# A change to a kernel

A Trainium2 kernel in raw Bass. Each change is traced through the code before it is run; then its result is given, and at the end why.

## The inputs

From the reference program:

~~~python
kernel_name = 'mk_gnn_preln_d4_gnn_r32_41b06c'
~~~

The reference program's inputs, by name, type and shape:

~~~text
x: float32 [3125, 96]
src: int32 [103125]
dst: int32 [103125]
edge_attr_64: float32 [103125, 64]
edge_weight: float32 [103125]
L1_gnn_W_e: float32 [256, 96]
L1_gnn_b_e: float32 [96]
L1_gnn_W_n: float32 [256, 96]
L1_gnn_b_n: float32 [96]
L2_gnn_W1: float32 [96, 96]
L2_gnn_b1: float32 [96]
L2_gnn_W2: float32 [96, 96]
L2_gnn_b2: float32 [96]
L2_gnn_gn1_w: float32 [96]
L2_gnn_gn1_b: float32 [96]
L2_gnn_gn1_a: float32 [96]
L2_gnn_gn2_w: float32 [96]
L2_gnn_gn2_b: float32 [96]
L2_gnn_gn2_a: float32 [96]
L3_gnn_W1: float32 [96, 96]
L3_gnn_b1: float32 [96]
L3_gnn_W2: float32 [96, 96]
L3_gnn_b2: float32 [96]
~~~

## The kernel

This version passes the check below. Parts that the changes do not touch are left out, as marked.

~~~python
from contextlib import ExitStack
import concourse.bass as bass
from concourse import mybir
F32, F16, BF16 = mybir.dt.float32, mybir.dt.float16, mybir.dt.bfloat16
I32, I16 = mybir.dt.int32, mybir.dt.int16
ALU = mybir.AluOpType
ACT = mybir.ActivationFunctionType
AX = mybir.AxisListType
P = 128
N, D, E, DE = 3125, 96, 103125, 64
NT = -(-N // P)
NP = NT * P
# ... lines 13 to 15 left out
WIN = 8
NW = NP // WIN
WPT = P // WIN
WC = WIN * NT
CH = 4
FEW = CH - 1
GW = 4
NG = NW // GW
GT = 2 * (GW - 1) + CH
FRONT = 2 * (GW - 1)
SE = 6
NS = 135
LONG = 4
NL = -(-NS // LONG)
TS = NS * SE
TAIL = -(-E // P) - (NS - 1) * SE
QW = 32
NO_NODE = 4000
H0 = 450
TCLAMP = -(-E // P)
ETC = TCLAMP + 16
ETB = TCLAMP + CH
ETK = FRONT + TCLAMP + GT + 2
# ... lines 39 to 42 left out
PARTS = 3
# ... lines 44 to 47 left out
RING = 5
EVAC0 = 7
TG = ((0, 7), (7, 13), (13, 19), (19, 25))
# ... lines 51 to 55 left out
SQ = 3
SPARE = range(13, 18)
class Scope:
    def __init__(self, nc, ctx, stage):
        self.nc, self.ctx, self.stage = nc, ctx, stage
    def sb(self, name, shape, dt):
        return self.ctx.enter_context(self.nc.sbuf_tensor(f"{self.stage}_{name}", shape, dt))
    def ps(self, name, shape, dt=F32):
        return self.ctx.enter_context(self.nc.psum_tensor(f"{self.stage}_{name}", shape, dt))
# ... lines 65 to 73 left out
def edge_ranges(nc, src_cols, dst_cols, dst_rows, w_cols, tab_d, tabs_d, base_d, row_d, pair_d, key, smod, weight, unscale, CT):
    with ExitStack() as ctx:
# ... lines 76 to 84 left out
        ident = m.sb("ident", [P, P], F32)
# ... lines 86 to 114 left out
        s_made = m.sem("constants_made")
# ... lines 116 to 131 left out
        def _(sp):
# ... lines 133 to 135 left out
            sp.wait_ge(s_made, 5)
# ... lines 137 to 147 left out
        def _(pool):
            small = dict(allow_small_or_imprecise_dtypes=True)
            nc.gpsimd.iota(colno[:, :], pattern=[[1, P]], base=0, channel_multiplier=0, **small).then_inc(s_made, 1)
            nc.gpsimd.iota(rowno[:, :], pattern=[[0, P]], base=0, channel_multiplier=1, **small).then_inc(s_made, 1)
            nc.gpsimd.memset(key[:, :], NOCOL).then_inc(s_made, 1)
            nc.gpsimd.memset(smod[:, :], 0.0).then_inc(s_made, 1)
            nc.gpsimd.memset(weight[:, :], 0.0).then_inc(s_made, 1)
            nc.gpsimd.iota(up[:, :], pattern=[[1, ET]], base=1, channel_multiplier=0, **small).then_inc(s_made, 1)
            nc.gpsimd.iota(down[:, :], pattern=[[-1, ET]], base=ET, channel_multiplier=0, **small).then_inc(s_made, 1)
            nc.gpsimd.iota(low[:, :], pattern=[[WIN, GW]], base=0, channel_multiplier=GW * WIN, **small).then_inc(s_made, 1)
            nc.gpsimd.iota(high[:, :], pattern=[[WIN, GW]], base=WIN, channel_multiplier=GW * WIN, **small).then_inc(s_made, 1)
            nc.gpsimd.iota(shift[:, :], pattern=[[2, GW]], base=0, channel_multiplier=0, **small).then_inc(s_made, 1)
            pool.wait_ge(s_part, 1)
            nc.gpsimd.tensor_tensor(rest, weight[:, :], pair[:, 1, :, 0], ALU.subtract).then_inc(s_rest, 1)
        @block.scalar
        def _(act):
            def twice(a, column):
                nc.scalar.activation(pair[:, a, :, :], column.unsqueeze(2).to_broadcast([P, ETK, 2]), ACT.Copy).then_inc(s_part, 1)
# ... lines 166 to 174 left out
        def _(pe):
# ... lines 176 to 182 left out
            pe.transpose(wide[0:1, 0:P], largest[:, :], ident[:, :]).then_inc(s_wide, 1)
# ... lines 184 to 186 left out
        def _(dve):
            do = Chain(dve, s_v)
            dve.wait_ge(s_made, 2)
            do(nc.vector.tensor_tensor(ident[:, :], rowno[:, :], colno[:, :], ALU.is_equal))
# ... lines 191 to 193 left out
            nc.vector.tensor_tensor(spread[:, 0, :, :], ident[:, :].unsqueeze(1).to_broadcast([P, EG, P]),
                                    least[:, :].unsqueeze(2).to_broadcast([P, EG, P]), ALU.mult).then_inc(s_diag, 1)
            do(nc.vector.tensor_reduce(most[:, :], rowsI[:, :, :], AX.X, ALU.max))
            do(nc.vector.tensor_scalar(most[:, :], most[:, :], float(N - 1), None, ALU.min))
            nc.vector.tensor_tensor(spread[:, 1, :, :], ident[:, :].unsqueeze(1).to_broadcast([P, EG, P]),
                                    most[:, :].unsqueeze(2).to_broadcast([P, EG, P]), ALU.mult).then_inc(s_diag, 1)
# ... lines 200 to 206 left out
            dve.wait_ge(s_made, 4)
            do(nc.vector.tensor_scalar(tileI, srcI[:, :], 7, None, ALU.logical_shift_right))
            do(nc.vector.tensor_scalar(srcI[:, :], srcI[:, :], P - 1, None, ALU.bitwise_and))
            do(nc.vector.scalar_tensor_tensor(key[:, edges], dstI[:, :], float(NT), tileI, ALU.mult, ALU.add))
            do(nc.vector.tensor_scalar(key[:, edges], key[:, edges], 0.5, None, ALU.mult))
# ... lines 212 to 224 left out
            dve.wait_ge(s_made, 10)
# ... lines 226 to 236 left out
            do(nc.vector.scalar_tensor_tensor(begin[:, :], r1[:, :], -1.0, shift[:, :], ALU.mult, ALU.subtract))
# ... lines 238 to 242 left out
            do(nc.vector.tensor_tensor(begin[:, :], group[:, 1:GW + 1], shift[:, :], ALU.subtract))
            do(nc.vector.tensor_reduce(group[:, GW + 1:], begin[:, :], AX.X, ALU.max))
            do(nc.vector.scalar_tensor_tensor(begin[:, 0:1], group[:, GW + 1:], float(-FEW), group[:, 0:1],
                                              ALU.add, ALU.is_gt))
            do(nc.vector.scalar_tensor_tensor(group[:, GW + 1:], group[:, GW + 1:], float(-CH), group[:, 0:1],
# ... lines 248 to 255 left out
            do(nc.vector.scalar_tensor_tensor(top[:, :], top[:, :], float(N - 1), base[:, :], ALU.min, ALU.subtract))
# ... lines 257 to 259 left out
            whole, odd = NS // LONG, NS % LONG
            for row, add, of in ((0, 0.0, base), (1, 1.0, spanI)):
                nc.vector.tensor_scalar(stepI[:, 0:whole, row, :], of[:, 0:whole * LONG].rearrange("p (e i) -> p e i", i=LONG),
                                        add, None, ALU.add).then_inc(s_tables, 1)
                nc.vector.tensor_scalar(stepI[:, whole, row, 0:odd], of[:, whole * LONG:],
                                        add, None, ALU.add).then_inc(s_tables, 1)
def build_matrices(nc, tab_d, pair_d, key, smod, weight, unscale, CT, indeg, spare, C_d, W_d):
    NCOL = 3
    HALF = WC // 2
    with ExitStack() as ctx:
        m = Scope(nc, ctx, "build")
        tab = m.sb("tab", [1, NG + 1, GW + 2], I16)
        colsM = m.sb("colsM", [P, HALF, 2], F16)
        colsS = m.sb("colsS", [P, P // 2, 2], F16)
# ... lines 274 to 293 stand in the diff
        s_ready = m.sem("identity_made")
        s_taken = m.sem("waits_taken")
        s_tab = m.sem("table_loaded")
        s_cols = m.sem("target_columns_made")
        s_sw = m.sem("source_columns_loaded")
        s_hot = m.sem("source_onehots")
        s_made = m.sem("target_onehots")
        s_built = m.sem("window_built")
        s_evac = m.sem("window_out")
        s_xstep = m.sem("more_columns_made")
# ... lines 304 to 307 left out
        s_cst = [m.sem(f"C_stored{b}") for b in range(2)]
        s_wst = [m.sem(f"W_stored{r}") for r in range(4)]
        block = ctx.enter_context(nc.Block())
        def group_range(eng, regs, g):
            eng.load(regs, tab[0:1, bass.ds(g, 1), :])
            why = "edge_ranges clamps the tables"
            first = nc.s_assert_within(eng.snap(regs[0]), 0, FRONT + TCLAMP, skip_runtime_bounds_check_because=why)
            ends = [nc.s_assert_within(eng.snap(regs[1 + i]), 1, FRONT + TCLAMP + 1,
                                       skip_runtime_bounds_check_because=why) for i in range(GW)]
            return first, ends
        def group_over(eng, reg, g):
            eng.load([reg], tab[0:1, bass.ds(g, 1), GW + 1:GW + 2])
            return nc.s_assert_within(eng.snap(reg), 0, 2, skip_runtime_bounds_check_because="two flags")
        @block.gpsimd
        def _(pool):
            small = dict(allow_small_or_imprecise_dtypes=True)
            nc.gpsimd.iota(colsM[:, :, :].rearrange("p a b -> p (a b)"), pattern=[[1, WC]], base=0,
                           channel_multiplier=0, **small).then_inc(s_const, 1)
            nc.gpsimd.iota(colsS[:, :, :].rearrange("p a b -> p (a b)"), pattern=[[1, P]], base=0,
                           channel_multiplier=0, **small).then_inc(s_const, 1)
            nc.gpsimd.iota(rowh, pattern=[[0, P]], base=0, channel_multiplier=1, **small).then_inc(s_const, 1)
            nc.gpsimd.iota(bases[:, 1, :], pattern=[[HALF, GW]], base=-GW * HALF, channel_multiplier=0,
                           **small).then_inc(s_const, 1)
            nc.gpsimd.memset(stride[:, :], float(GW * HALF)).then_inc(s_const, 1)
            pool.wait_ge(s_const, 5)
            pool.wait_ge(s_tab, 16)
            reg = pool.alloc_register("pool_bound")
            def columns(b, g):
                pool.load([reg], tab[0:1, bass.ds(g, 1), 0:1])
# ... lines 337 to 349 stand in the diff
                        key[:, bass.ds(t + 2 * odd, 2 * CH)].rearrange("p (i c) -> p i c", c=CH).unsqueeze(3).to_broadcast([P, 2, CH, 2]),
                        at.unsqueeze(2).unsqueeze(3).to_broadcast([P, 2, CH, 2]), ALU.subtract).then_inc(s_cols, 1)
                pool.wait_ge(s_cols, n + 3)
                pool.sem_inc(s_taken, 1)
            with pool.Fori(0, NG // 2) as pair:
                columns(0, pair * 2)
                columns(1, pair * 2 + 1)
            columns(0, NG)
        @block.sync
        def _(sp):
            sp.dma_start(tab[:, :, :], tab_d[0:NG + 1, :].rearrange("(o q) b -> o q b", o=1)).then_inc(s_tab, 16)
            reg = sp.alloc_register("sp_bound")
            def columns(b, g):
                sp.load([reg], tab[0:1, bass.ds(g, 1), 0:1])
                t = nc.s_assert_within(sp.snap(reg), 0, FRONT + TCLAMP,
                                       skip_runtime_bounds_check_because="edge_ranges clamps the tables")
                sp.dma_start(sw[:, b, :, :, :].rearrange("p a t z -> p a (t z)"),
                             pair_d[:, :, bass.ds(t * 2, 2 * GT)]).then_inc(s_sw, 16)
            def store(j, b):
                for u in range(WPT):
# ... lines 370 to 376 stand in the diff
                            columns(u // GW % 2, g + 2)
                    sp.wait_ge(s_evac, j * (2 * WPT) + 2 * u + 2 + EVAC0)
# ... lines 379 to 385 stand in the diff
            columns(1, 1)
            with sp.Fori(0, NT // 2) as pair:
                store(pair * 2, 0)
                store(pair * 2 + 1, 1)
            store(NT - 1, 0)
            for b in range(2):
                sp.wait_ge(s_cst[b], 16 * (NT // 2 + 1 - b) + 1)
            for r in range(4):
                sp.wait_ge(s_wst[r], 16 * (NW // 4) + 1)
        @block.vector
        def _(dve):
            dve.wait_ge(s_const, 5)
            nc.vector.tensor_tensor(ident[:, :], rowh, colsS[:, :, :].rearrange("p a b -> p (a b)"), ALU.is_equal).then_inc(s_ready, 1)
            nc.vector.tensor_scalar(colsM[:, :, :], colsM[:, :, :], 0.5, None, ALU.mult).then_inc(s_ready, 1)
            dve.wait_ge(s_ready, 2)
            dve.wait_ge(s_tab, 16)
            regs = [dve.alloc_register(f"dve_bound{r}") for r in range(GW + 2)]
            over = dve.alloc_register("dve_over")
            more = dve.alloc_register("dve_more")
            dve.reg_mov(more, 0)
# ... lines 406 to 439 stand in the diff
                dve.wait_ge(s_xstep, n + 3)
                nc.vector.tensor_tensor(Mx[:, :], colsM[:, :, :].rearrange("p a b -> p (a b)"),
                                        kx[:, :].to_broadcast([P, WC]), ALU.is_equal).then_inc(s_xstep, 1)
                nc.vector.tensor_tensor(restx[:, 0:1], weight[:, bass.ds(t, 1)], wx[:, 0:1], ALU.subtract).then_inc(s_xstep, 1)
                dve.wait_ge(s_xstep, n + 5)
                nc.vector.tensor_copy(wx[:, 1:2], restx[:, 0:1]).then_inc(s_xstep, 1)
                dve.wait_ge(s_xstep, n + 6)
# ... lines 447 to 477 stand in the diff
            for b in range(2):
                pe.sem_inc(s_cst[b], 1)
            for r in range(4):
                pe.sem_inc(s_wst[r], 1)
            pe.wait_ge(s_tab, 16)
            pe.wait_ge(s_ready, 2)
            regs = [pe.alloc_register(f"pe_bound{r}") for r in range(GW + 2)]
            over = pe.alloc_register("pe_over")
            more = pe.alloc_register("pe_more")
            pe.reg_mov(more, 0)
            def products(b, i, tiles):
                for u in tiles:
# ... lines 490 to 496 stand in the diff
            def more_products(i):
                for part in range(PARTS):
                    out = win[:, i, 0:WC] if part == 0 else win[:, i, WC:2 * WC]
                    mm = pe.matmul(out, Sx[:, part, :], Mx[:, :], start=False, stop=False, skip_group_check=True)
                return mm
            def turn(j, b):
                pe.wait_ge(s_ct, j * len(TG) + len(TG))
# ... lines 504 to 519 stand in the diff
                        with pe.If(past > 1):
                            first, ends = group_range(pe, regs, g)
                            with pe.If(ends[i] > first + (2 * i + CH)):
                                with pe.Fori(first + (2 * i + CH), ends[i], 1):
                                    pe.reg_add(more, more, 1)
                                    pe.wait_ge(s_xmade, pe.snap(more))
                                    more_products(i).then_inc(s_xused, 1)
                        products(q % 2, i, range(FEW - 1, FEW)).then_inc(s_built, 1)
                        if before and q == 0 and i == 1:
                            turn(j - 1, 1 - b)
            node_tile(0, 0, False)
            with pe.Fori(0, NT // 4) as four:
                for u in range(4):
                    node_tile(four * 4 + 1 + u, (1 + u) % 2, True)
            turn(NT - 1, 0)
        @block.scalar
        def _(act):
            act.preload_act_table(ACT.Copy)
            def turned(j, g):
                first, end = TG[g]
                act.wait_ge(s_tp, j * len(TG) + g + 1)
                nc.scalar.activation(CT[:, bass.ds(j, 1), first * P:end * P],
                                     tp[:, g, 0:end - first, :].rearrange("p k d -> p (k d)").unsqueeze(1), ACT.Copy,
                                     accum_out=indeg[:, bass.ds(j * len(TG) + g, 1)]).then_inc(s_ct, 1)
# ... lines 544 to 551 stand in the diff
                    nc.scalar.activation(Wwin[:, u % 4, :], win[:, u % 4, WC:2 * WC], ACT.Copy,
                                         scale=unscale[:, :]).then_inc(s_evac, 1)
                    if before and u in (3, 5, 7, 9):
                        turned(j - 1, (u - 3) // 2)
            act.wait_ge(s_ready, 2)
            node_tile(0, 0, False)
            with act.Fori(0, NT // 2) as pair:
                node_tile(pair * 2 + 1, 1, True)
                node_tile(pair * 2 + 2, 0, True)
            for g in range(len(TG)):
                turned(NT - 1, g)
def layernorm_relu(nc, do, act_do, x, out, stat, scratch, eps=LN_EPS):
# ... lines 564 to 566 left out
    do(nc.vector.tensor_tensor(out, x, mean.unsqueeze(2).to_broadcast([P, NT, D]), ALU.subtract))
# ... lines 568 to 572 left out
    do(nc.vector.scalar_tensor_tensor(out, out, 0.0, rstd.unsqueeze(2).to_broadcast([P, NT, D]), ALU.max, ALU.mult))
def propagate(nc, x_in, x, CT, indeg, src_cols, We, be, Wn, bn, ident, first, P_d, Q_d):
# ... lines 575 to 578 left out
    with ExitStack() as ctx:
# ... lines 580 to 582 left out
        U = m.sb("U", [P, 2, NT, 2, D], F16)
        one = m.sb("one", [P, 1], F16)
# ... lines 585 to 601 left out
        tp = m.ps("tp", [P, 512])
        deg = tp
# ... lines 604 to 630 left out
        def _(sp):
            sp.dma_start(x[:, :, :], x_in.rearrange("(k p) f -> p k f", p=P)).then_inc(s_x, 16)
            for i, (w, b) in enumerate(((We, be), (Wn, bn))):
                sp.dma_start(Wt[:, 0, i * D:(i + 1) * D], w[0:D, :]).then_inc(s_w, 16)
                sp.dma_start(Wt[:, 1, i * D:(i + 1) * D], w[D:2 * D, :]).then_inc(s_w, 16)
                sp.dma_start(bias[:, i * D:(i + 1) * D],
                             b.rearrange("(o f) -> o f", o=1).to_broadcast([P, D])).then_inc(s_w, 16)
            sp.dma_start(first[:, :], src_cols[:, 0:SE]).then_inc(s_w, 16)
# ... lines 639 to 649 left out
        def _(pool):
            small = dict(allow_small_or_imprecise_dtypes=True)
            nc.gpsimd.iota(ident[:, :], pattern=[[1, P]], base=0, channel_multiplier=0, **small).then_inc(s_c, 1)
            nc.gpsimd.iota(rowno[:, :], pattern=[[0, 1]], base=0, channel_multiplier=1, **small).then_inc(s_c, 1)
        @block.vector
        def _(dve):
# ... lines 656 to 663 left out
            do(nc.vector.tensor_scalar(ident[:, :], ident[:, :], rowno[:, :], None, ALU.is_equal))
# ... lines 665 to 676 left out
            do(nc.vector.tensor_tensor(g[:, :, :], h[:, :, :], gd[:, :].unsqueeze(2).to_broadcast([P, NT, D]), ALU.mult))
# ... lines 678 to 680 left out
            do(nc.vector.tensor_tensor(h[:, :, :], h[:, :, :], U[:, 0, :, 0, :], ALU.subtract))
# ... lines 682 to 687 left out
            def moments(q):
# ... lines 689 to 692 left out
                do(nc.vector.tensor_tensor(g[:, t, :], x[:, t, :], mean[:, t].unsqueeze(2).to_broadcast([P, 5, D]), ALU.subtract))
# ... lines 694 to 697 left out
            def normal(q):
# ... lines 699 to 701 left out
                do(nc.vector.scalar_tensor_tensor(g[:, t, :], g[:, t, :], 0.0, rstd[:, t].unsqueeze(2).to_broadcast([P, 5, D]),
# ... lines 703 to 731 left out
            def step(nxt, at, n):
                for k in range(NT):
# ... lines 734 to 737 left out
                    nc.vector.tensor_tensor(d[:, k % RING, :], v[:, k % RING, :], U[:, nxt, k, 0, :], ALU.subtract).then_inc(s_d, 1)
# ... lines 739 to 744 left out
        def _(act):
# ... lines 746 to 758 left out
            def last_step():
                for k in range(STEPS):
# ... lines 761 to 765 left out
                    if 0 <= t < NT:
                        act.wait_ge(s_tp, t + 1)
                        nc.scalar.activation(hT[:, t % 2, :], tp[0:D, 0:P], ACT.Copy).then_inc(s_hT, 1)
# ... lines 769 to 792 left out
        def _(pe):
# ... lines 794 to 796 left out
            for k in range(NT):
                for t in range(NT):
                    mm = pe.matmul(deg[:, k:k + 1], CT[:, t, k * P:(k + 1) * P], one[:, :],
                                   start=(t == 0), stop=(t == NT - 1))
            mm.then_inc(s_deg, 1)
            def node_tile(cur, k, n):
                pe.wait_ge(s_lo, n + k + 1)
                pe.wait_ge(s_s, n + k + 1)
                for t in range(NT):
                    if k == 0:
                        pe.wait_ge(s_u, n + t + 1)
                    mm = pe.matmul(acc[:, k % RING, 0:2 * D], CT[:, t, k * P:(k + 1) * P],
                                   U[:, cur, t, :, :].rearrange("p a f -> p (a f)"),
                                   start=(t == 0), stop=(t == NT - 1))
                mm.then_inc(s_acc, 1)
# ... lines 812 to 814 left out
            def last_step(cur):
                for k in range(NT + PROD):
# ... lines 817 to 819 left out
                    if 0 <= t < NT:
# ... lines 821 to 823 left out
                        pe.transpose(tp[0:D, 0:P], g[:, t, :], ident[:, :]).then_inc(s_tp, 1)
# ... lines 825 to 838 left out
def gated_edges(nc, src_cols, dst_cols, w_cols, attr, We, Wn, tabs_d, base_d, row_d, P_d, Q_d, ident, first_srcs, x, wdeg):
    D2 = 2 * D
    DK = DE + QW
    DG = D + 2
    with ExitStack() as ctx:
        m = Scope(nc, ctx, "layer1")
        aggT = m.sb("aggT", [DG, NP], F32)
# ... lines 846 to 854 left out
        strides = m.sb("strides", [P, NP // QW + 1], F32)
# ... lines 856 to 869 left out
        G = m.sb("G", [P, 2, SE, DG], F32)
# ... lines 871 to 883 left out
        s_taken = m.sem("waits_taken")
# ... lines 885 to 910 left out
        def step_ranges(eng, reg):
            return nc.s_assert_within(eng.snap(reg), 1, NP // QW, skip_runtime_bounds_check_because=why)
        def four_steps(eng, bases, counts, turn):
            eng.load(bases + counts, tab[0:1, bass.ds(turn, 1), :])
        def keep_three(eng, past, regs):
            for a, b in zip(past, regs[LONG - 3:]):
# ... lines 917 to 919 left out
        def past(b, v):
            return nc.s_assert_within(b + v * QW, 0, N - 1, skip_runtime_bounds_check_because=why)
        @block.sync
        def _(sp):
            bases = [sp.alloc_register(f"sp_base{r}") for r in range(LONG)]
# ... lines 925 to 938 left out
            def loads(j, s):
                two = slice(2 * j, 2 * j + 2)
                edges = bass.ds(s * (SE * P), 2 * SE * P)
                sp.wait_ge(s_z, s + 2)
                sp.sem_inc(s_taken, 1)
                sp.dma_start(rows[DE:DK, two, :].rearrange("p i e -> p (i e)"),
                             row_d[:, edges].to_broadcast([QW, 2 * SE * P])).then_inc(s_pair[j], 16)
                sp.dma_start(left[0:DE, two, :].rearrange("p i e -> p (i e)"), attr[:, edges]).then_inc(s_pair[j], 16)
                for i in range(2 * j, 2 * j + 2):
                    sp.dma_start(right[DE:DK, i, :], Q_d[bass.ds(step_base(sp, bases[i]), QW), :]).then_inc(s_pair[j], 16)
            def more_loads(base, count):
                b = step_base(sp, base)
                n = step_ranges(sp, count)
                with sp.If(n > 1):
                    with sp.Fori(1, n, 1) as v:
                        sp.wait_ge(s_xz, sp.snap(more) + 1)
                        sp.sem_inc(s_taken, 1)
                        sp.reg_add(more, more, 1)
                        sp.dma_start(rightx[DE:DK, :], Q_d[bass.ds(past(b, v), QW), :]).then_inc(s_xQ, 16)
            four_steps(sp, bases, counts, 0)
            loads(0, 0)
            with sp.Fori(0, NL - 1) as four:
                loads(1, four * LONG + 2)
                for i in range(2):
                    more_loads(bases[i], counts[i])
# ... lines 964 to 974 left out
        def _(pool):
# ... lines 976 to 978 left out
            nc.gpsimd.iota(strides[:, :], pattern=[[QW, NP // QW + 1]], base=0, channel_multiplier=0, **small).then_inc(s_c, 1)
            for s in range(NS):
# ... lines 981 to 985 left out
                for u in range(tiles(s)):
                    at_u = first_srcs[:, u:u + 1] if s == 0 else srcs[:, s * SE + u:s * SE + u + 1]
                    nc.gpsimd.indirect_dma_start(
                        R[:, i, u, :], None, P_d,
                        bass.IndirectOffsetOnAxis(ap=at_u, axis=0)).then_inc(s_R[i], 16)
        @block.vector
        def _(dve):
            do = Chain(dve, s_v)
            bases = [dve.alloc_register(f"dve_base{r}") for r in range(LONG)]
# ... lines 995 to 1001 left out
            def turned(i, s, turn):
                if i % 2 == 0:
                    dve.wait_ge(s_pair[i // 2], turn * 64 + 64)
                nc.vector.tensor_scalar(left[DE:DK, i, :], rows[DE:DK, i, :], offs[DE:DK, bass.ds(s, 1)], None,
                                        ALU.is_equal).then_inc(s_hT, 1)
            def more_turned(i, s, count):
                n = step_ranges(dve, count)
                with dve.If(n > 1):
                    with dve.Fori(1, n, 1) as v:
# ... lines 1011 to 1015 left out
                        nc.vector.tensor_scalar(leftx[DE:DK, :], rows[DE:DK, i, :], offx[DE:DK, :], None,
                                                ALU.is_equal).then_inc(s_xT, 1)
                    dve.wait_ge(s_xz, dve.snap(more_t) + 1)
                    dve.sem_inc(s_taken, 1)
            def onehots(h, s):
                nc.vector.tensor_copy(G[:, h, :, D:D + 1], ew[:, bass.ds(s * SE, SE)].unsqueeze(2))
                nc.vector.tensor_tensor(hot[:, h, :, :], slots[:, :].unsqueeze(1).to_broadcast([P, SE, QW]),
                                        near[:, bass.ds(s * SE, SE)].unsqueeze(2).to_broadcast([P, SE, QW]),
                                        ALU.is_equal)
# ... lines 1025 to 1029 left out
            def logs(h, i, s):
# ... lines 1031 to 1034 left out
                nc.vector.scalar_tensor_tensor(z[:, h, 0:n, 0:D], R[:, i, 0:n, 0:D], 0.0, y[:, h, 0:n, 0:D],
                                               ALU.min, ALU.subtract).then_inc(s_ms, 1)
# ... lines 1037 to 1044 left out
            def accumulate(h, s, base, count):
# ... lines 1046 to 1051 left out
                first = (s + 2) * SE
                if not isinstance(s, int):
                    first = nc.s_assert_within(first, 0, TS + SE,
                                               skip_runtime_bounds_check_because="one range before the first step")
                with dve.If(n > 1):
                    with dve.Fori(1, n, 1) as v:
                        dve.reg_add(more_a, more_a, 1)
                        nc.vector.tensor_tensor(nearx[:, :], near[:, bass.ds(first, SE)],
                                                strides[:, bass.ds(v, 1)].to_broadcast([P, SE]), ALU.subtract).then_inc(s_xnear, 1)
                        dve.wait_ge(s_xnear, dve.snap(more_a))
                        nc.vector.tensor_tensor(hotx[:, :, :], slots[:, :].unsqueeze(1).to_broadcast([P, SE, QW]),
                                                nearx[:, :].unsqueeze(2).to_broadcast([P, SE, QW]),
                                                ALU.is_equal).then_inc(s_xhot, 1)
# ... lines 1065 to 1068 left out
                        dve.sem_inc(s_taken, 1)
# ... lines 1070 to 1168 left out
        def _(pe):
# ... lines 1170 to 1176 left out
            bases = [pe.alloc_register(f"pe_base{r}") for r in range(LONG)]
# ... lines 1178 to 1188 left out
            def sums(i, s, turn, count):
# ... lines 1190 to 1200 left out
                with pe.If(n > 1):
                    with pe.Fori(1, n, 1):
# ... lines 1203 to 1205 left out
                        for u in range(last + 1):
                            mm = pe.matmul(out[u], leftx[:, u * P:(u + 1) * P], rightx[:, :], start=False, stop=False,
                                           skip_group_check=True)
                        mm.then_inc(s_xz, 1)
# ... lines 1210 to 1212 left out
            def aggregate(h, s, count):
# ... lines 1214 to 1217 left out
                for u in range(last + 1):
                    mm = pe.matmul(acc[h][0:DG, 0:QW], G[:, h, u, :], hot[:, h, u, :], start=(u == 0), stop=(u == last))
                mm.then_inc(s_seg, 1)
                with pe.If(n > 1):
                    with pe.Fori(1, n, 1):
                        pe.reg_add(more_s, more_s, 1)
                        pe.wait_ge(s_xhot, pe.snap(more_s))
                        for u in range(last + 1):
                            mm = pe.matmul(acc[h][0:DG, 0:QW], G[:, h, u, :], hotx[:, u, :], start=(u == 0),
                                           stop=(u == last))
                        mm.then_inc(s_xseg, 1)
# ... lines 1229 to 1244 left out
            for k in range(NT):
                q = k // 5
                mm = pe.transpose(turn[q // 3][:, q % 3, k % 5 * DG:(k % 5 + 1) * DG], aggT[:, k * P:(k + 1) * P],
                                  ident[0:DG, 0:DG])
                if k % 5 == 4:
                    mm.then_inc(s_turn, 1)
# ... lines 1251 to 1270 left out
def residual_gcn(nc, x, ident, C_d, layers):
    slots, last = turn_plan()
    halves = (range(0, NT // 2), range(NT // 2, NT))
    with ExitStack() as ctx:
# ... lines 1275 to 1296 left out
        tp = m.ps("tp", [P, 512])
# ... lines 1298 to 1330 left out
        def _(sp):
            for i, (w, b, gw, gb, ga) in enumerate(layers):
                sp.dma_start(W[:, i, :], w).then_inc(s_par, 16)
                for q, vct in enumerate((b, gw, gb, ga)):
                    sp.dma_start(vec[:, i, q, :], vct.rearrange("(o f) -> o f", o=1).to_broadcast([P, D])).then_inc(s_par, 16)
# ... lines 1336 to 1355 left out
        def _(dve):
# ... lines 1357 to 1362 left out
            def centre(q):
# ... lines 1364 to 1366 left out
                nc.vector.tensor_tensor(h[:, t, :], x[:, t, :], mean_x[:, t].unsqueeze(2).to_broadcast([P, 5, D]),
                                        ALU.subtract).then_inc(s_xc, 1)
# ... lines 1369 to 1380 left out
            def low(i, q):
                t = piece(q)
                dve.wait_ge(s_hi, 5 * i + q + 1)
                nc.vector.tensor_tensor(U[:, t, 1, :], h[:, t, :], U[:, t, 0, :], ALU.subtract).then_inc(s_U, 1)
# ... lines 1385 to 1417 left out
            def shifted(i):
# ... lines 1419 to 1421 left out
                nc.vector.tensor_tensor(cv[:, 0, :], cv[:, 0, :], mid, ALU.subtract).then_inc(s_cv0, 1)
# ... lines 1423 to 1492 left out
        def _(act):
# ... lines 1494 to 1508 left out
            def turned(i, n):
# ... lines 1510 to 1512 left out
                nc.scalar.activation(hT[:, n % 2, :], tp[0:D, 0:P], ACT.Copy).then_inc(s_hT, 1)
# ... lines 1514 to 1552 left out
        def _(pe):
# ... lines 1554 to 1556 left out
            def turn(i, n):
# ... lines 1558 to 1560 left out
                pe.transpose(tp[0:D, 0:P], agg[:, n % AB, :], ident[:, :]).then_inc(s_tp, 1)
# ... lines 1562 to 1569 left out
            for i in range(NL):
# ... lines 1571 to 1576 left out
                for j in range(FIRST):
                    for k in range(20, NT):
                        mm = product(j, k)
                    mm.then_inc(s_acc, 1)
                if i == 0:
                    pe.wait_ge(s_W, 2)
                for n in range(FIRST, NT):
                    for half in range(2):
# ... lines 1585 to 1593 left out
                        if half == 0:
                            if i == 0:
                                for q, (first, end) in enumerate(CG):
                                    if n == first:
                                        pe.wait_ge(s_C[q], 16 * (end - first))
                            pe.wait_ge(s_agg, i * NT + n - FIRST + 1)
                        for k in halves[half]:
                            mm = product(n, k)
                    mm.then_inc(s_acc, 1)
# ... lines 1603 to 1609 left out
                for n, rows in ((NT - 2, P), (NT - 1, LAST)):
# ... lines 1611 to 1614 left out
                    mm = pe.matmul(tot[:, D:2 * D], ones[0:rows, :], sq[0:rows, n % SQ, :], start=False, stop=(n == NT - 1),
                                   skip_group_check=True)
                mm.then_inc(s_tot, 1)
# ... lines 1618 to 1629 left out
def weighted_gcn(nc, x, W_d, wdeg, layers, out):
    RW = 9
    RT = 3
# ... lines 1633 to 1637 left out
    with ExitStack() as ctx:
# ... lines 1639 to 1642 left out
        V = m.sb("V", [P, NL, NT, D], F32)
        ident = m.sb("ident", [P, P], F32)
# ... lines 1645 to 1651 left out
        part = m.sb("part", [P, 2, D], F32)
        ex = m.sb("ex", [P, 5, D], F32)
        tp = m.ps("tp", [P, 4, 512])
# ... lines 1655 to 1683 left out
        def _(sp):
            for i, (w, b) in enumerate(layers):
                sp.dma_start(W[:, i, :], w).then_inc(s_par, 16)
                sp.dma_start(bias[:, i, :], b.rearrange("(o f) -> o f", o=1).to_broadcast([P, D])).then_inc(s_par, 16)
# ... lines 1688 to 1704 left out
        def _(dve):
# ... lines 1706 to 1711 left out
            def log_softmax(g):
# ... lines 1713 to 1722 left out
                nc.vector.tensor_tensor(x[:, t, :], x[:, t, :], stat[:, 2, t].unsqueeze(2).to_broadcast([P, 5, D]),
                                        ALU.subtract).then_inc(s_fin, 1)
# ... lines 1725 to 1780 left out
        def _(act):
# ... lines 1782 to 1800 left out
            def turned(i, k):
                act.wait_ge(s_tp, i * NT + k + 1)
                nc.scalar.activation(hT[:, k % 2, :], tp[0:D, k % 4, 0:P], ACT.Copy if i == 0 else ACT.Relu).then_inc(s_hT, 1)
# ... lines 1804 to 1825 left out
        def _(pe):
            pe.wait_ge(s_par, 16 * 2 * NL)
            def turned(i, k):
# ... lines 1829 to 1832 left out
                pe.transpose(tp[0:D, k % 4, 0:P], h[:, k, :], ident[:, :]).then_inc(s_tp, 1)
            def product(i, k):
                pe.wait_ge(s_hT, i * NT + k + 1)
                pe.matmul(tp[:, k % 4, P:P + D], hT[:, k % 2, :], W[:, i, :], start=True, stop=True).then_inc(s_pr, 1)
# ... lines 1837 to 1842 left out
            for i in range(NL):
                base = i * NT
                for n in range(NT):
# ... lines 1846 to 1849 left out
                    for k in range(NT):
                        if n == 0:
                            pe.wait_ge(s_V, base + k + 1)
                        mm = pe.matmul(acc[:, n % 4, 0:D], turn[:, (base + n) % RT, k, :], V[:, i, k, :],
                                       start=(k == 0), stop=(k == NT - 1))
                    mm.then_inc(s_acc, 1)
# ... lines 1856 to 1864 left out
def gnn(nc, x, src_cols, dst_cols, dst_rows, attr, w_cols, We, be, Wn, bn, W1, b1, W2, b2,
# ... lines 1866 to 1875 left out
    with ExitStack() as outer:
        o = Scope(nc, outer, "nodes")
        xs = o.sb("x", [P, NT, D], F32)
        ident = o.sb("ident", [P, P], F32)
        first = o.sb("first_sources", [P, SE], I32)
        with ExitStack() as inner:
            g = Scope(nc, inner, "graph")
            indeg = g.sb("indeg", [P, NT * len(TG)], F32)
            CT = g.sb("CT", [P, NT, NP], F16)
            with ExitStack() as ctx:
                m = Scope(nc, ctx, "edges")
                key = m.sb("key", [P, ETK], F32)
# ... lines 1888 to 1933 left out
~~~

## The check

Each version is built for the chip and then run in the instruction-level simulator with its race detector on. The run must end, and the outputs must be finite and agree with the reference within bounds. A version can fail by a data race, a semaphore race, a deadlock, NaN or inf, wrong values, a read of memory that it has not written, or a refusal by the build. The simulator fills memory that was never written with NaN and refuses most reads of bytes that still belong to an earlier tile.

## Change 1, to the kernel above

~~~diff
--- before.py
+++ after.py
@@ -274,20 +274,20 @@
         ident = m.sb("ident", [P, P], F16)
         bases = m.sb("bases", [P, 2, GW], F32)
         stride = m.sb("stride", [P, GW], F32)
-        kw = m.sb("kw", [P, 2, GW, CH, 2], F16)
+        kw = m.sb("kw", [P, 2, CH, GW, 2], F16)
         sw = m.sb("sw", [P, 2, PARTS, GT, 2], F16)
         words = spare[:, :, :].rearrange("p k f -> p (k f)")
-        MW = GW * CH * HALF
-        M = words[:, 0:MW].bitcast(F16).rearrange("p (i c a z) -> p i c a z", i=GW, c=CH, z=2)
-        Wwin = words[:, MW:MW + 4 * WC].rearrange("p (r c) -> p r c", r=4)
+        CW = NP // 2
+        Wwin = words[:, CW:CW + 4 * WC].rearrange("p (r c) -> p r c", r=4)
+        M = m.sb("M", [P, 2, CH, GW, HALF, 2], F16)
         S = m.sb("S", [P, 2, PARTS, GT, P // 2, 2], F16)
-        Cblk = m.sb("Cblk", [P, 2, NT, P], F16)
+        Cblk = [words[:, 0:CW].bitcast(F16).rearrange("p (k d) -> p k d", d=P), m.sb("Cblk", [P, NT, P], F16)]
         kx = m.sb("kx", [P, 1], F16)
         wx = m.sb("wx", [P, PARTS - 1], F16)
         restx = m.sb("restx", [P, 1], F32)
         Mx = m.sb("Mx", [P, WC], F16)
         Sx = m.sb("Sx", [P, PARTS, P], F16)
-        rowh = Cblk[:, 0, 0, :]
+        rowh = Cblk[0][:, 0, :]
         win = m.ps("win", [P, 4, 512])
         tp = m.ps("tp", [P, 4, 8, P], F16)
         s_const = m.sem("constants_made")
@@ -337,13 +337,13 @@
                 t = nc.s_assert_within(pool.snap(reg), 0, FRONT + TCLAMP,
                                        skip_runtime_bounds_check_because="edge_ranges clamps the tables")
                 n = g * NCOL
-                pool.wait_ge(s_made, g * GW + GW + 1)
+                pool.wait_ge(s_hot, g + 1)
                 pool.sem_inc(s_taken, 1)
                 nc.gpsimd.tensor_tensor(bases[:, b, :], bases[:, 1 - b, :], stride[:, :], ALU.add).then_inc(s_cols, 1)
                 pool.wait_ge(s_cols, n + 1)
                 pool.sem_inc(s_taken, 1)
                 for odd in range(2):
-                    pairs = kw[:, b, :, :, :].rearrange("p (i o) c z -> p i o c z", o=2)[:, :, odd, :, :]
+                    pairs = kw[:, b, :, :, :].rearrange("p c (i o) z -> p i o c z", o=2)[:, :, odd, :, :]
                     at = bases[:, b, :].rearrange("p (i o) -> p i o", o=2)[:, :, odd]
                     nc.gpsimd.tensor_tensor(
                         pairs,
@@ -370,7 +370,7 @@
                     if u % GW == 0:
                         g = j * (WPT // GW) + u // GW
                         if u < WPT - GW or not isinstance(j, int):
-                            sp.wait_ge(s_made, g * GW + 1 + 2 * GW)
+                            sp.wait_ge(s_made, g + 1)
                             sp.sem_inc(s_taken, 1)
                             sp.wait_ge(s_sw, (g + 2) * 16)
                             sp.sem_inc(s_taken, 1)
@@ -379,7 +379,7 @@
                     sp.dma_start(W_d[bass.ds(j, 1), :, u * WC:(u + 1) * WC].rearrange("o p c -> p (o c)"),
                                  Wwin[:, u % 4, :]).then_inc(s_wst[u % 4], 16)
                 sp.dma_start(C_d[bass.ds(j, 1), :, :].rearrange("o p c -> p (o c)"),
-                             Cblk[:, b, :, :].rearrange("p k d -> p (k d)")).then_inc(s_cst[b], 16)
+                             Cblk[b].rearrange("p k d -> p (k d)")).then_inc(s_cst[b], 16)
             sp.wait_ge(s_tab, 16)
             columns(0, 0)
             sp.wait_ge(s_sw, 16)
@@ -406,34 +406,22 @@
             TILE = [P, GT, P // 2, 2]
             def sources(b, g):
                 dve.wait_ge(s_sw, g * 16 + 16)
-                nc.vector.tensor_tensor(S[:, bass.ds(b, 1), 0, :, :, :].rearrange("p o t a z -> p (o t) a z"),
-                                        colsS[:, :, :].unsqueeze(1).to_broadcast(TILE),
-                                        sw[:, bass.ds(b, 1), 0, :, :].rearrange("p o t z -> p (o t) z").unsqueeze(2).to_broadcast(TILE),
-                                        ALU.is_equal).then_inc(s_hot, 1)
-            def weighted(b, part, g):
-                if part == 0:
-                    dve.wait_ge(s_hot, g + 1)
-                nc.vector.tensor_tensor(S[:, bass.ds(b, 1), 1 + part, :, :, :].rearrange("p o t a z -> p (o t) a z"),
-                                        S[:, bass.ds(b, 1), 0, :, :, :].rearrange("p o t a z -> p (o t) a z"),
-                                        sw[:, bass.ds(b, 1), 1 + part, :, :].rearrange("p o t z -> p (o t) z").unsqueeze(2).to_broadcast(TILE),
-                                        ALU.mult)
-            def targets(b, i, w, past):
-                def onehots(first, end):
-                    shape = [P, end - first, HALF, 2]
-                    return nc.vector.tensor_tensor(
-                        M[:, i, first:end, :, :], colsM[:, :, :].unsqueeze(1).to_broadcast(shape),
-                        kw[:, bass.ds(b, 1), i, first:end, :].rearrange("p o c z -> p (o c) z").unsqueeze(2).to_broadcast(shape),
-                        ALU.is_equal)
-                dve.wait_ge(s_built, w + 1)
-                dve.sem_inc(s_taken, 1)
-                with dve.If(past > 0):
-                    onehots(FEW, CH)
-                onehots(0, FEW).then_inc(s_made, 1)
+                nc.vector.tensor_tensor(S[:, b, 0, :, :, :], colsS[:, :, :].unsqueeze(1).to_broadcast(TILE),
+                                        sw[:, b, 0, :, :].unsqueeze(2).to_broadcast(TILE), ALU.is_equal).then_inc(s_hot, 1)
+            def targets(b, first, end):
+                shape = [P, (end - first) * GW, HALF, 2]
+                nc.vector.tensor_tensor(M[:, b, first:end, :, :, :].rearrange("p c i a z -> p (c i) a z"),
+                                        colsM[:, :, :].unsqueeze(1).to_broadcast(shape),
+                                        kw[:, b, first:end, :, :].rearrange("p c i z -> p (c i) z").unsqueeze(2).to_broadcast(shape),
+                                        ALU.is_equal)
+            def weighted(b, part):
+                return nc.vector.tensor_tensor(S[:, b, 1 + part, :, :, :], S[:, b, 0, :, :, :],
+                                               sw[:, b, 1 + part, :, :].unsqueeze(2).to_broadcast(TILE), ALU.mult)
             def one_more(b, i, t):
                 dve.wait_ge(s_xused, dve.snap(more) + 1)
                 n = dve.snap(more) * 6
                 dve.reg_add(more, more, 1)
-                nc.vector.tensor_tensor(kx[:, :], key[:, bass.ds(t, 1)], bases[:, bass.ds(b, 1), i], ALU.subtract).then_inc(s_xstep, 1)
+                nc.vector.tensor_tensor(kx[:, :], key[:, bass.ds(t, 1)], bases[:, b, i:i + 1], ALU.subtract).then_inc(s_xstep, 1)
                 nc.vector.tensor_copy(wx[:, 0:1], weight[:, bass.ds(t, 1)]).then_inc(s_xstep, 1)
                 nc.vector.tensor_tensor(Sx[:, 0, :], colsS[:, :, :].rearrange("p a b -> p (a b)"),
                                         smod[:, bass.ds(t, 1)].to_broadcast([P, P]), ALU.is_equal).then_inc(s_xstep, 1)
@@ -447,31 +435,31 @@
                 nc.vector.tensor_tensor(Sx[:, 1:PARTS, :], Sx[:, 0, :].unsqueeze(1).to_broadcast([P, PARTS - 1, P]),
                                         wx[:, :].unsqueeze(2).to_broadcast([P, PARTS - 1, P]), ALU.mult).then_inc(s_xmade, 1)
             def group(b, g):
+                dve.wait_ge(s_built, g * GW + GW)
+                dve.sem_inc(s_taken, 1)
+                sources(b, g)
                 past = group_over(dve, over, g)
-                for i in range(GW):
-                    if i == 0:
-                        dve.wait_ge(s_cols, g * NCOL + NCOL)
-                    targets(b, i, g * GW + i, past)
-                    with dve.If(past > 1):
-                        first, ends = group_range(dve, regs, g)
+                dve.wait_ge(s_cols, g * NCOL + NCOL)
+                dve.sem_inc(s_taken, 1)
+                with dve.If(past > 0):
+                    targets(b, FEW, CH)
+                targets(b, 0, FEW)
+                dve.wait_ge(s_hot, g + 2)
+                weighted(b, 0)
+                weighted(b, 1).then_inc(s_made, 1)
+                with dve.If(past > 1):
+                    first, ends = group_range(dve, regs, g)
+                    for i in range(GW):
                         with dve.If(ends[i] > first + (2 * i + CH)):
                             with dve.Fori(first + (2 * i + CH), ends[i], 1) as t:
                                 one_more(b, i, t)
-                    if i == 0:
-                        dve.wait_ge(s_built, g * GW + GW)
-                        sources(b * -1 + 1, g + 1)
-                    elif i < PARTS:
-                        weighted(b * -1 + 1, i - 1, g + 1)
-            sources(0, 0)
-            for part in range(PARTS - 1):
-                weighted(0, part, 0)
+            dve.sem_inc(s_hot, 1)
             with dve.Fori(0, NG // 2) as pair:
-                with dve.Fori(0, 2) as b:
+                for b in range(2):
                     group(b, pair * 2 + b)
         @block.tensor
         def _(pe):
-            pe.sem_inc(s_built, GW)
-            pe.sem_inc(s_made, 2 * GW)
+            pe.sem_inc(s_built, 2 * GW)
             pe.sem_inc(s_xused, 1)
             pe.sem_inc(s_evac, EVAC0)
             pe.sem_inc(s_ct, 4)
@@ -490,7 +478,7 @@
                     for part in range(PARTS):
                         out = win[:, i, 0:WC] if part == 0 else win[:, i, WC:2 * WC]
                         mm = pe.matmul(out, S[:, b, part, 2 * i + u, :, :].rearrange("p a z -> p (a z)"),
-                                       M[:, i, u, :, :].rearrange("p a z -> p (a z)"),
+                                       M[:, b, u, i, :, :].rearrange("p a z -> p (a z)"),
                                        start=(u == 0 and part == 0), stop=(u == FEW - 1 and part in (0, PARTS - 1)),
                                        skip_group_check=True)
                 return mm
@@ -504,16 +492,16 @@
                 pe.wait_ge(s_evac, j * (2 * WPT) + 2 * WPT + EVAC0 - 1)
                 for g, (first, end) in enumerate(TG):
                     for k in range(first, end):
-                        mm = pe.transpose(tp[:, g, k - first, :], Cblk[:, b, k, :], ident[:, :])
+                        mm = pe.transpose(tp[:, g, k - first, :], Cblk[b][:, k, :], ident[:, :])
                     mm.then_inc(s_tp, 1)
             def node_tile(j, b, before):
                 for q in range(WPT // GW):
                     g = j * (WPT // GW) + q
                     past = group_over(pe, over, g)
+                    pe.wait_ge(s_made, g + 1)
                     for i in range(GW):
                         w = g * GW + i
                         pe.wait_ge(s_evac, 2 * w + 1)
-                        pe.wait_ge(s_made, w + 1 + 2 * GW)
                         products(q % 2, i, range(FEW - 1))
                         with pe.If(past > 0):
                             products(q % 2, i, range(FEW, CH))
@@ -544,8 +532,8 @@
             def node_tile(j, b, before):
                 act.wait_ge(s_cst[b], (j - b) * 8 + 1)
                 for u in range(WPT):
-                    act.wait_ge(s_built, j * WPT + u + 1 + GW)
-                    nc.scalar.activation(Cblk[:, b, :, u * WIN:(u + 1) * WIN],
+                    act.wait_ge(s_built, j * WPT + u + 1 + 2 * GW)
+                    nc.scalar.activation(Cblk[b][:, :, u * WIN:(u + 1) * WIN],
                                          win[:, u % 4, 0:WC].rearrange("p (d k) -> p k d", d=WIN),
                                          ACT.Copy, scale=0.5).then_inc(s_evac, 1)
                     act.wait_ge(s_wst[u % 4], j * 64 + u // 4 * 16 + 1)
~~~

### Trace

1. Hunks in order.
 - 274: `kw` becomes `[P,2,CH,GW,2]`. `M` leaves `words` for a new SBUF tensor `[P,2,CH,GW,HALF,2]` F16. `Cblk[0]` moves into `words[:,0:CW]`, `Cblk[1]` is a new tensor `[P,NT,P]`, and `rowh` follows `Cblk[0]`.
 - 337: Pool waits on `s_hot` instead of `s_made`, and the `pairs` view is reordered.
 - 370, 379: SP waits `s_made >= g+1`, and the store reads `Cblk[b]`.
 - 406, 447: DVE works group by group with a static `b`; `s_made` counts groups and `s_hot` gets a starting increment. The lookahead `sources(b * -1 + 1, g + 1)` goes.
 - 447, 504: PE seeds `s_built` with 8 and waits `s_made >= g+1` once per group.
 - 544: ACT waits `s_built >= w+1+2*GW`.

2. Constants: NT=25, NP=3200, NW=400, HALF=100, WC=200, CH=4, GW=4, NG=100, GT=10. CW=1600 words, equal to the old MW=4*4*100=1600, so `Wwin` stays at words 1600..2399. `Cblk[0]` needs 25*128*2=6400 bytes, which is 1600 words. No overlap.

3. Does PE or ACT meet wrong `s_built` values? The seed is 8 and each window adds 1. Group g reuses the buffers of g-2, whose last window leaves the count at 4(g-1)+8=4g+4. DVE waits `g*GW+GW`: g=0 needs 4, g=2 needs 12 (8 plus four windows), g=99 needs 400. ACT for window w needs w+9, the value after that window. These agree, and M and S are both indexed by b, so reuse is covered.

4. Is `s_hot` consistent? `dve.sem_inc(s_hot, 1)`, then one increment per group. Group g waits g+2 before `weighted`: 2, 52 and 101 for g=0, 50 and 99, each reached by its own `sources`. Pool waits g+1, meaning `sources` of g-1 finished; it follows `targets` and `one_more` of g-2 in the VectorE queue, strict FIFO by the TensorE page of the Trainium skill. `columns(0, NG)` needs 101, reached after group 99. Closed.

5. Does `s_made` fit? It starts at 0 and `weighted(b, 1)` adds 1 per group. PE needs 1, 51, 100 for g=0, 50, 99. SP loading g+2 into `sw[b]` needs g+1, so group g has read its columns. `one_more` comes after the increment, and PE waits `s_xmade` only after passing `s_made`, so no circular wait arises.

6. Are the new operands well formed? `kw[:, b, first:end]` has c step 8 and i step 2, so (c i) merges; M has c step 800 and i step 200, merging likewise. TILE and `shape` are four-dimensional as before. PE takes `M[:, b, u, i]`, 200 contiguous F16 elements. The Pool view gives [P,2,CH,2], the shape of its inputs. `rowh` is written by Pool before `s_const` reaches 5 and read before ACT passes `s_ready >= 2`. These hold.

7. Which waits went with the removed lookahead? The old `sources` for g=99 waited `s_sw >= 100*16+16 = 1616`. SP still runs `if u < WPT - GW`: for j=24, u=0,4,8 give g=96,97,98 and loads 98, 99, 100. Before load 100 it waits (98+2)*16=1600. DVE's last `sources` is now g=99, waiting 1600. No printed line waits 1616; SP's ending waits name only `s_cst` and `s_wst`. So no printed wait names the own count of the last transfer into `sw[:, 0]` when the block ends. The DMA page of the Trainium skill says two DMAs through one engine are not ordered. It is open whether a later stage reusing those bytes, or the semaphore, would meet an unordered write. This is likely a runtime fault.

8. Space. `M` adds 2*4*4*100*2*2=12800 bytes and `Cblk` shrinks from 12800 to 6400; net +6400 bytes per partition. The live set during the build, per partition:
 - outer scopes: `xs` 25*96*4=9600, `ident` 512, `first` 24, `indeg` 400, `CT` 25*3200*2=160000: 170536.
 - edges: TCLAMP=806, ETK=6+806+10+2=824. `key` F32 is 3296. `smod` and `weight` are full-width too, since `twice` broadcasts a column to ETK and `weight` is subtracted against `pair`. Their dtypes are left out; if they are SBUF tensors of their own, F16 gives at least 1648 each: 6592.
 - build: `tab` 101*6*2=1212, `colsM` 400, `colsS` 256, `ident` 256, `bases` 32, `stride` 16, `kw` 128, `sw` 240, `M` 12800, `S` 2*3*10*128*2=15360, `Cblk` 6400, `kx`, `wx`, `restx` 10, `Mx` 400, `Sx` 768: 38278.
 On that count the total is at least 170536+6592+38278=215406, or 218702 with F32 columns, before padding.

9. Against which limit? The SBUF page of the Trainium skill gives 224 KiB active and about 208 KiB usable after the descriptor scratch, 212992 bytes. This kernel issues Pool DMAs through `indirect_dma_start`, so the scratch is needed. On that count the old total is 6400 lower: 209006 to 212302, which fits, with only about 500 bytes left at F32. On that count the new total exceeds about 208 KiB by about 2,600 bytes at the least and about 5,900 at F32.

10. Could something in the sum be absent? The `with` nesting holds `CT`, `indeg` and the outer tensors open around the edges scope. `build_matrices` takes `key`, `smod`, `weight` and `CT` as arguments and writes into `CT`. `words` is storage lent to the build, filled to word 2400, and 2400 words is exactly the size of `xs`. If `spare` were another tensor, the sum would only rise. Nothing printed shrinks it.

11. Weighing. The group pipeline's counts agree. Two faults likely remain: the unwaited load 100 at the end of the build stage, which would bite at run time, and an SBUF total above the usable 208 KiB, met while the kernel is built. The space fault comes first and is independent of schedule. The doubt is whether the allocator reserves the full scratch; with all 224 KiB open, the allocation would fit and the stray load would be the remaining risk. The forecast is that the build refuses the allocation.

Verdict before the run: the build refuses it (chance of passing: 23 in 100).

### Result

The version passed the check. It also gave the right result on a Trainium2 chip.

## Why change 1 passed

A near version failed with a semaphore race:

~~~text
SemaphoreRace: DVE (I-958) increments semaphore 124:build_source_onehots from 1 to 2 and is not ordered after Pool (I-295)'s wait for it >= 1, which can be met by PE (I-1511) (incremented it to 1) and also by this update: on hardware the wait may pass after either.
~~~

From that version to this one:

~~~diff
--- before.py
+++ after.py
@@ -371,5 +371,5 @@
                         g = j * (WPT // GW) + u // GW
                         if u < WPT - GW or not isinstance(j, int):
-                            sp.wait_ge(s_made, g + 2)
+                            sp.wait_ge(s_made, g + 1)
                             sp.sem_inc(s_taken, 1)
                             sp.wait_ge(s_sw, (g + 2) * 16)
@@ -441,4 +441,5 @@
                 past = group_over(dve, over, g)
                 dve.wait_ge(s_cols, g * NCOL + NCOL)
+                dve.sem_inc(s_taken, 1)
                 with dve.If(past > 0):
                     targets(b, FEW, CH)
@@ -453,4 +454,5 @@
                             with dve.Fori(first + (2 * i + CH), ends[i], 1) as t:
                                 one_more(b, i, t)
+            dve.sem_inc(s_hot, 1)
             with dve.Fori(0, NG // 2) as pair:
                 for b in range(2):
@@ -459,6 +461,4 @@
         def _(pe):
             pe.sem_inc(s_built, 2 * GW)
-            pe.sem_inc(s_made, 1)
-            pe.sem_inc(s_hot, 1)
             pe.sem_inc(s_xused, 1)
             pe.sem_inc(s_evac, EVAC0)
@@ -499,5 +499,5 @@
                     g = j * (WPT // GW) + q
                     past = group_over(pe, over, g)
-                    pe.wait_ge(s_made, g + 2)
+                    pe.wait_ge(s_made, g + 1)
                     for i in range(GW):
                         w = g * GW + i
~~~

The easiest place to break was the moved Pool gate, `pool.wait_ge(s_hot, g + 1)`. It needs a starting count because the 100 groups give only 100 increments from `sources`, while `columns(0, NG)` waits for 101 and DVE itself waits for `g + 2` in group g. Here the start is `dve.sem_inc(s_hot, 1)`, ahead of the group loop on the engine whose `sources` makes every later increment. The count runs from 1 to 101: group g needs g+1, and `columns(0, NG)` needs 101.

In the near version PE gave that start with `pe.sem_inc(s_hot, 1)`. The message reports the result: Pool's wait for 1 could be met by PE (I-1511) or by the DVE update (I-958), with nothing ordering that update after the wait. The rule comes from the message: a wait must not be meetable by an alternative increment that is ordered neither after the wait nor after the increments that the wait counts. With both increments on DVE, in program order, the seed always comes first.

The same hunk drops PE's seed of `s_made`. In the passing code only `weighted(b, 1).then_inc(s_made, 1)` raises it, and `g + 1` matches that zero start.

Buffer reuse holds through `s_built`: the seed of 8 makes `g * GW + GW` mean that group g-2 is finished, and `M` and `S` both have two halves.

The trace in hindsight. Step 8 failed. It counted `smod` and `weight` as SBUF tensors of their own, while `gnn` makes both of them views of `CT`. Without them step 8's minimum, 215406 bytes, becomes about 212,110, within about 208 KiB. The build accepted the kernel, so that result and the SBUF page's usable figure agree here. Step 11 doubted the scratch, not the sum, and still chose refusal.

Step 4 counted `s_hot` correctly but never asked which engines increment it. `dve.sem_inc(s_hot, 1)` beside `sources` showed a single engine, which is the real reason for safety.

Step 7's count stands: load 100 lifts `s_sw` to 1616 while the last printed wait is 1600, and the passing version has this. Calling it "a runtime fault" went too far. The run reported none.

To carry over. When a wait is moved to a semaphore that needs a starting count, check which engine supplies the seed as well as the total: a seed from another engine than the later increments can leave a wait that either may meet.
